# A change to a kernel

A Trainium2 kernel in Tile for eight cores. Each change is traced through the code before it is run; then its result is given, and at the end why.

## The inputs

From the reference program:

~~~python
kernel_name = 'mk_decoder_preln_d1_seqx_r2_07b9dd'
~~~

The reference program's inputs, by name, type and shape, before any split over the cores:

~~~text
x: bfloat16 [2, 2048, 512]
ctx_1024: bfloat16 [2, 154, 512]
L0_attn_w_qkv: bfloat16 [512, 1536]
L0_attn_proj_matrix: bfloat16 [16, 32, 128]
L0_attn_w_out: bfloat16 [512, 512]
L0_attn_b_out: bfloat16 [512]
L0_xattn_Wq: bfloat16 [512, 512]
L0_xattn_bq: bfloat16 [512]
L0_xattn_Wk: bfloat16 [512, 512]
L0_xattn_bk: bfloat16 [512]
L0_xattn_Wv: bfloat16 [512, 512]
L0_xattn_bv: bfloat16 [512]
L0_xattn_Wo: bfloat16 [512, 512]
L0_xattn_bo: bfloat16 [512]
L0_ffn_router_w: bfloat16 [512, 8]
L0_ffn_w_gate: bfloat16 [8, 512, 256]
L0_ffn_w_up: bfloat16 [8, 512, 256]
L0_ffn_w_down: bfloat16 [8, 256, 512]
L0_ffn_ws_gate: bfloat16 [512, 512]
L0_ffn_ws_up: bfloat16 [512, 512]
L0_ffn_ws_down: bfloat16 [512, 512]
~~~

## The kernel

This version passes the check below.

~~~python
from contextlib import ExitStack
import concourse.bass as bass
from concourse import mybir
F32 = mybir.dt.float32
BF16 = mybir.dt.bfloat16
AF = mybir.ActivationFunctionType
ALU = mybir.AluOpType
AX = mybir.AxisListType
GROUP = [list(range(8))]
T = 512
NT = 4
NH = 2
TH = T // NH
TPH = NT // NH
D = 512
KC = 4
H = 16
SK = 154
KP = 160
SCALE = 1.0 / (32.0 ** 0.5)
W4 = 15
def input_shard_spec():
    return {
        "x": ("core_a", ("core_b", "hbm"), None),
        "ctx_1024": ("core_a", None, None),
        "L0_xattn_Wk": (("core_b", "hbm"), None),
        "L0_xattn_Wv": (("core_b", "hbm"), None),
        "L0_xattn_bk": (("core_b", "hbm"),),
        "L0_xattn_bv": (("core_b", "hbm"),),
        "L0_xattn_Wq": (("core_a", "core_b", "hbm"), None),
        "L0_xattn_Wo": (("core_a", "core_b", "hbm"), None),
    }
def kernel(tc, ins, outs):
    nc = tc.nc
    out = outs[0]
    pid_v = nc.vector.partition_id()
    pid_g = nc.gpsimd.partition_id()
    with ExitStack() as st:
        wp = st.enter_context(tc.sbuf_pool(name="wp", bufs=1))
        sp = st.enter_context(tc.sbuf_pool(name="sp", bufs=1))
        tp = st.enter_context(tc.sbuf_pool(name="tp", bufs=2))
        pp = st.enter_context(tc.psum_pool(name="pp", bufs=4))
        def ps1(name, half):
            return pp.tile([128, 512], F32, name=name, tag="ps%d" % half)
        def pfb(name, half):
            return pp.tile([128, 8, 128], BF16, name=name, tag="ps%d" % half)
        def w4(name):
            return wp.tile([128, 4, 512], BF16, name=name, tag="w4", bufs=W4)
        def m8k(k, name, shape):
            return sp.tile([128] + shape, BF16, name=name, tag="m%d" % k, bufs=1)
        nc.scalar.preload_act_table_set("natural_log_exp_and_others")
        x_sb = wp.tile([128, NT, D], BF16, name="x_sb")
        xv = ins["x"][0].rearrange("(t p) d -> p t d", p=128)
        for t in range(NT):
            (nc.scalar if t % 2 else nc.sync).dma_start(out=x_sb[:, t, :], in_=xv[:, t, :])
        w_k, w_v, w_q = w4("w_k"), w4("w_v"), w4("w_q")
        wv = ins["L0_attn_w_qkv"].rearrange("(c p) o -> p c o", p=128)
        nc.sync.dma_start(out=w_k[:], in_=wv[:, :, 512:1024])
        def load_w(name, key, eng, after=None):
            t_ = w4(name)
            if after is not None:
                nc.gpsimd.tensor_copy(t_[0:1, 0, 0:1], after)
            eng.dma_start(out=t_[:], in_=ins[key].rearrange("(c p) o -> p c o", p=128))
            return t_
        eps5 = wp.tile([128, 1], F32, name="eps5")
        nc.vector.memset(eps5[:], 1e-5)
        eps8 = wp.tile([128, 1], F32, name="eps8")
        nc.vector.memset(eps8[:], 1e-8)
        ident = wp.tile([128, 128], BF16, name="ident")
        nc.gpsimd.memset(ident[:], 1.0)
        nc.gpsimd.affine_select(out=ident[:], in_=ident[:], pattern=[[-1, 128]], compare_op=ALU.is_equal,
                                fill=0.0, base=0, channel_multiplier=1)
        prc = wp.tile([128, 4, 128], BF16, name="prc")
        pv_ = ins["L0_attn_proj_matrix"].rearrange("(g j) d f -> j d g f", j=4)
        for j in range(4):
            nc.sync.dma_start(out=prc[32 * j:32 * j + 32, :, :], in_=pv_[j])
        nc.sync.dma_start(out=w_v[:], in_=wv[:, :, 1024:1536])
        pk1, pk2 = w4("pk1"), w4("pk2")
        ctx_sb, wkv_n, wqo_n = pk1[:, 0:2, :], pk1[:, 2:4, :], pk2[0:64, 0:2, :]
        nc.sync.dma_start(out=w_q[:], in_=wv[:, :, 0:512])
        nc.sync.dma_start(out=wkv_n[:, 0, :], in_=ins["L0_xattn_Wk"][:, :])
        nc.sync.dma_start(out=wkv_n[:, 1, :], in_=ins["L0_xattn_Wv"][:, :])
        nc.gpsimd.dma_start(out=ctx_sb[:, 0, :], in_=ins["ctx_1024"][0, 0:128, :])
        nc.gpsimd.dma_start(out=ctx_sb[0:26, 1, :], in_=ins["ctx_1024"][0, 128:154, :])
        nc.sync.dma_start(out=wqo_n[:, 0, :], in_=ins["L0_xattn_Wq"][:, :])
        nc.sync.dma_start(out=wqo_n[:, 1, :], in_=ins["L0_xattn_Wo"][:, :])
        wout = load_w("wout", "L0_attn_w_out", nc.sync)
        bq_r = wp.tile([128, 4], BF16, name="bq_r")
        bk_r = wp.tile([128, 1], BF16, name="bk_r")
        nc.gpsimd.dma_start(out=bq_r[:], in_=ins["L0_xattn_bq"].rearrange("(g p) -> p g", p=128))
        nc.gpsimd.dma_start(out=bk_r[:], in_=ins["L0_xattn_bk"][:].unsqueeze(1))
        brow = wp.tile([1, 3, D], BF16, name="brow")
        nc.gpsimd.dma_start(out=brow[:, 0, 0:128], in_=ins["L0_xattn_bv"][:].unsqueeze(0))
        for i, k in ((1, "L0_attn_b_out"), (2, "L0_xattn_bo")):
            nc.gpsimd.dma_start(out=brow[:, i, :], in_=ins[k][:].unsqueeze(0))
        rw = wp.tile([128, KC, 8], BF16, name="rw")
        nc.gpsimd.dma_start(out=rw[:], in_=ins["L0_ffn_router_w"].rearrange("(c p) e -> p c e", p=128))
        ones = wp.tile([128, 128], BF16, name="ones")
        nc.gpsimd.memset(ones[:], 1.0)
        onesT = wp.tile([128, 128], BF16, name="onesT")
        nc.gpsimd.memset(onesT[:], 0.0)
        for j in range(4):
            nc.gpsimd.memset(onesT[32 * j:32 * j + 26, 32 * j:32 * j + 32], 1.0)
        id4 = wp.tile([128, 4], BF16, name="id4")
        oneh = wp.tile([128, 4, 128], BF16, name="oneh")
        oneht = wp.tile([128, 4, 4, 32], BF16, name="oneht")
        nc.gpsimd.memset(oneht[:], 0.0)
        for j in range(4):
            nc.gpsimd.tensor_copy(id4[32 * j:32 * j + 32, :], ident[32 * j:32 * j + 32, 32 * j:32 * j + 4])
        nc.gpsimd.tensor_copy(oneh[:], id4[:].unsqueeze(2).to_broadcast([128, 4, 128]))
        for j in range(4):
            nc.gpsimd.tensor_copy(oneht[32 * j:32 * j + 32, :, j, 0:26],
                                  id4[32 * j:32 * j + 32, :].unsqueeze(2).to_broadcast([32, 4, 26]))
        nm_all = wp.tile([128, NT, 4, 32], BF16, name="nm_all")
        nc.gpsimd.memset(nm_all[:], 0.0)
        ctxT = wp.tile([128, KC, SK], BF16, name="ctxT")
        ctxR = wp.tile([128, KC, 4, 32], BF16, name="ctxR")
        nc.gpsimd.memset(ctxR[:], 0.0)
        ktl = wp.tile([128, 4, 4, 32], BF16, name="ktl")
        nc.gpsimd.memset(ktl[:], 0.0)
        PK, PV, PT_, PQ, PO, PN = 0, 154, 282, 410, 666, 922
        pay = wp.tile([128, PN], BF16, name="pay")
        nc.gpsimd.memset(pay[:, PT_:PQ], 0.0)
        nident = wp.tile([128, 128], BF16, name="nident")
        nc.gpsimd.tensor_scalar(out=nident[:], in0=ident[:], scalar1=-1.0, scalar2=None, op0=ALU.mult)
        def small(shape, name, half, bufs=2, dt=F32):
            return tp.tile([128] + shape, dt, name=name, tag="%s%d" % (name, half), bufs=bufs)
        def ln_tile(src, t, dst, eng, half):
            s6, mv, rs = small([6], "s6", half, 4), small([2], "mv", half, 4), small([1], "rs", half, 4)
            nc.vector.bn_stats(out=s6[:], in_=src[:, t, :])
            nc.vector.bn_aggr(out=mv[:], in_=s6[:])
            nc.scalar.activation(out=rs[:], in_=mv[:, 1:2], func=AF.Ln, bias=eps5[:])
            nc.scalar.activation(out=rs[:], in_=rs[:], func=AF.Exp, scale=-0.5)
            xh = small([D], "xh", half, dt=BF16)
            nc.vector.tensor_scalar(out=xh[:], in0=src[:, t, :], scalar1=mv[:, 0:1], scalar2=rs[:],
                                    op0=ALU.subtract, op1=ALU.mult)
            ps = pfb("psT", half)
            for c in range(KC):
                nc.tensor.transpose(out=ps[:, c, :], in_=xh[:, c * 128:(c + 1) * 128], identity=ident[:])
            if eng == 0:
                nc.scalar.copy(out=dst, in_=ps[:, 0:4, :])
            else:
                nc.vector.tensor_copy(dst, ps[:, 0:4, :])
        xT1 = w4("xT1")
        kT = w4("kT")
        for t in range(NT):
            ln_tile(x_sb, t, xT1[:, :, t * 128:(t + 1) * 128], 0, 1)
        def keys(hf):
            cs = slice(hf * TH, (hf + 1) * TH)
            for gp in range(2):
                ps = ps1("ps_k", 0)
                for i in range(2):
                    g = 2 * gp + i
                    for c in range(KC):
                        nc.tensor.matmul(ps[:, i * TH:(i + 1) * TH], w_k[:, c, g * 128:(g + 1) * 128], xT1[:, c, cs],
                                         start=c == 0, stop=c == KC - 1)
                o, i_ = kT[:, 2 * gp:2 * gp + 2, cs], ps[:].rearrange("p (g t) -> p g t", g=2)
                if gp == 0:
                    nc.vector.tensor_copy(o, i_)
                else:
                    nc.scalar.copy(out=o, in_=i_)
        keys(0)
        warm = wp.tile([128, 512], BF16, name="warm")
        nc.vector.memset(warm[:].bitcast(F32), 0.0)
        ps = ps1("ps_w", 0)
        for _ in range(16):
            nc.tensor.matmul(ps[:], warm[:, 0:128], warm[:], start=True, stop=True)
        va = sp.tile([128, NT, H, 33], BF16, name="va", tag="big", bufs=1)
        nc.gpsimd.memset(va[:, :, :, 32:33], 1.0)
        def elu1(ps, n, on_act, r, e):
            if on_act:
                nc.scalar.activation(out=r, in_=ps, func=AF.Relu)
            else:
                nc.vector.tensor_scalar(out=r, in0=ps, scalar1=0.0, scalar2=None, op0=ALU.max)
            nc.tensor.matmul(ps, nident[:], r, start=False, stop=True, skip_group_check=True)
            nc.scalar.activation(out=e, in_=ps, func=AF.Exp)
        kvp = [ps1("ps_kv", 1) for _ in range(2)]
        def kv_products(t, j, r, e):
            for n, feat in enumerate((r, e)):
                for g in range(4):
                    k = 4 * (g % 2) + j
                    nc.tensor.matmul(kvp[g // 2][:, 33 * k:33 * k + 33], feat[:, 128 * g:128 * g + 128], va[:, t, 4 * g + j, :],
                                     start=t == 0 and n == 0 and k == 0, stop=t == NT - 1 and n == 1, skip_group_check=True)
        def values(t):
            ps = ps1("ps_v", 1)
            for c in range(KC):
                nc.tensor.matmul(ps[:], xT1[:, c, t * 128:(t + 1) * 128], w_v[:, c, :], start=c == 0, stop=c == KC - 1)
            nc.scalar.copy(out=va[:, t, :, 0:32], in_=ps[:].rearrange("p (h d) -> p h d", h=H))
        pending = []
        for t in range(NT):
            if t == 2:
                keys(1)
            for jp in range(2):
                js = (2 * jp, 2 * jp + 1)
                pss = {j: ps1("ps_kf", 0) for j in js}
                for g in range(4):
                    for j in js:
                        r_ = slice(32 * j, 32 * j + 32)
                        nc.tensor.matmul(pss[j][:, g * 128:(g + 1) * 128], kT[r_, g, t * 128:(t + 1) * 128], prc[r_, g, :],
                                         start=g == 0, stop=False, tile_position=(32 * j, 0), skip_group_check=True)
                for j in js:
                    r = tp.tile([128, 512], BF16, name="eR", bufs=5)
                    e = tp.tile([128, 512], BF16, name="eE", bufs=5)
                    elu1(pss[j][:], j, False, r[:], e[:])
                    pending.append((t, j, r, e))
                if jp == 0:
                    values(t)
                while len(pending) > 2:
                    kv_products(*pending.pop(0))
        for p_ in pending:
            kv_products(*p_)
        kv_mine = sp.tile([128, 528], BF16, name="kv_mine")
        nc.vector.tensor_copy(kv_mine[:, 0:264], kvp[0][:, 0:264])
        nc.scalar.copy(out=kv_mine[:, 264:528], in_=kvp[1][:, 0:264])
        kv_all = m8k(0, "kv_all", [8, 528])
        with tc.collective(replica_groups=GROUP, shared_outs=[kv_all[:]], sems=1) as cc:
            (recv,) = cc.sems
            inc = cc.remote_dma_broadcast_einops(kv_all[:], kv_mine[:], remote_sem=recv, repeat="R p f -> S p R f")
            cc.wait_inc(recv, inc, acquire=[kv_all[:]])
        def idx(g, j):
            return g // 2 * 8 + j // 2 * 4 + j % 2 * 2 + g % 2
        def row_pairs(fn, name):
            for gp in range(2):
                for jp in range(2):
                    ps = ps2(name)
                    for i in range(2):
                        for b in range(2):
                            fn(2 * gp + i, 2 * jp + b, ps[:, b, i * TH:(i + 1) * TH])
                    yield gp * 8 + jp * 4, ps
        qT = w4("qT")
        for g in range(4):
            ps = ps1("ps_q", 1)
            for c in range(KC):
                nc.tensor.matmul(ps[:], w_q[:, c, g * 128:(g + 1) * 128], xT1[:, c, :], start=c == 0, stop=c == KC - 1)
            nc.scalar.copy(out=qT[:, g, :], in_=ps[:])
        qfs = [m8k(1, "qf0", [H, TH]), m8k(3, "qf1", [H, TH])]
        def qfeat(hf):
            qf = qfs[hf]
            pend = []
            def add(k, r, e):
                eng = nc.vector if hf == 0 else nc.gpsimd
                eng.tensor_tensor(out=qf[:, k:k + 2, :].rearrange("p a b -> p (a b)"), in0=r[:], in1=e[:], op=ALU.add)
            for gp in range(2):
                for jp in range(2):
                    js = (2 * jp, 2 * jp + 1)
                    pss = {j: ps1("ps_qf", hf) for j in js}
                    for i in range(2):
                        for j in js:
                            r = slice(32 * j, 32 * j + 32)
                            nc.tensor.matmul(pss[j][:, i * TH:(i + 1) * TH], prc[r, 2 * gp + i, :], qT[r, 2 * gp + i, hf * TH:(hf + 1) * TH],
                                             start=i == 0, stop=False, tile_position=(32 * j, 0), skip_group_check=True)
                    for j in js:
                        r = tp.tile([128, 512], BF16, name="eR", bufs=5)
                        e = tp.tile([128, 512], BF16, name="eE", bufs=5)
                        elu1(pss[j][:], j, False, r[:], e[:])
                        pend.append((gp * 8 + j * 2, r, e))
                        if len(pend) > 2:
                            add(*pend.pop(0))
                    yield
            for p_ in pend:
                add(*p_)
            yield
        x1 = sp.tile([128, NT, D], F32, name="x1")
        base = nc.vector.snap(pid_v & 4)
        kv = sp.tile([128, H, 33], BF16, name="kv")
        ksb = sp.tile([128, H, 32], BF16, name="ksb")
        def sum_kv():
            s01 = x1[:].rearrange("p a b -> p (a b)")[:, 0:1056].rearrange("p (a b) -> p a b", a=2)
            nc.vector.tensor_tensor(out=s01, in0=kv_all[:, bass.ds(base, 2), :], in1=kv_all[:, bass.ds(base + 2, 2), :], op=ALU.add)
            nc.vector.tensor_tensor(out=kv[:].rearrange("p h c -> p (h c)"), in0=s01[:, 0, :], in1=s01[:, 1, :], op=ALU.add)
            nc.vector.tensor_copy(ksb[:], kv[:, :, 32:33].to_broadcast([128, H, 32]))
        with tc.manual_schedule(engines={mybir.EngineType.DVE}):
            for n, _ in enumerate(qfeat(0)):
                if n == 2:
                    sum_kv()
        ps = pfb("psctx", 1)
        for c in range(KC):
            nc.tensor.transpose(out=ps[:, c, :], in_=ctx_sb[:, 0, c * 128:(c + 1) * 128], identity=ident[:])
            nc.tensor.transpose(out=ps[:, 4 + c, 0:26], in_=ctx_sb[0:26, 1, c * 128:(c + 1) * 128], identity=ident[0:26, 0:26])
        nc.scalar.copy(out=ctxT[:, :, 0:128], in_=ps[:, 0:4, :])
        nc.scalar.copy(out=ctxT[:, :, 128:154], in_=ps[:, 4:8, 0:26])
        for j in range(4):
            nc.gpsimd.tensor_copy(ctxR[:, :, j, 0:26], ctxT[:, :, 128:154])
        wkvT = pk2[:, 2:4, :].rearrange("p b (c f) -> p b c f", c=KC)
        ps = pfb("psw", 1)
        for b in range(2):
            for c in range(KC):
                nc.tensor.transpose(out=ps[:, 4 * b + c, :], in_=wkv_n[:, b, c * 128:(c + 1) * 128], identity=ident[:])
        nc.scalar.copy(out=wkvT.rearrange("p b c f -> p (b c f)"), in_=ps[:].rearrange("p b f -> p (b f)"))
        ps = pfb("psw", 1)
        for b in range(2):
            for c in range(KC):
                nc.tensor.transpose(out=ps[:, 4 * b + c, 0:64], in_=wqo_n[:, b, c * 128:(c + 1) * 128], identity=ident[0:64, 0:64])
        nc.scalar.copy(out=pay[:, PQ:PN].rearrange("p (b f) -> p b f", f=64), in_=ps[:, :, 0:64])
        bq_f = wp.tile([128, 4], F32, name="bq_f")
        bk_f = wp.tile([128, 1], F32, name="bk_f")
        nc.gpsimd.tensor_copy(bq_f[:], bq_r[:])
        nc.gpsimd.tensor_copy(bk_f[:], bk_r[:])
        ps = ps1("ps_xk", 1)
        for c in range(KC):
            nc.tensor.matmul(ps[:, 0:SK], wkvT[:, 0, c, :], ctxT[:, c, :], start=c == 0, stop=c == KC - 1)
        nc.scalar.activation(out=pay[:, PK:PK + SK], in_=ps[:, 0:SK], func=AF.Identity, bias=bk_f[:])
        ps = ps1("ps_xv", 1)
        for c in range(KC):
            nc.tensor.matmul(ps[:, 0:128], ctxT[:, c, 0:128], wkvT[:, 1, c, :], start=c == 0, stop=False)
        nc.tensor.matmul(ps[:, 0:128], ones[0:1, :], brow[:, 0, 0:128], start=False, stop=True)
        for c in range(KC):
            nc.tensor.matmul(ps[:, 128:256], ctxR[:, c].rearrange("p j i -> p (j i)"), wkvT[:, 1, c, :], start=c == 0, stop=False)
        nc.tensor.matmul(ps[:, 128:256], ones[0:1, :], brow[:, 0, 0:128], start=False, stop=True)
        nc.scalar.copy(out=pay[:, PV:PV + 128], in_=ps[:, 0:128])
        for j in range(4):
            nc.vector.tensor_copy(pay[32 * j:32 * j + 26, PT_ + 32 * j:PT_ + 32 * j + 32], ps[32 * j:32 * j + 26, 128 + 32 * j:160 + 32 * j])
        pay_all = sp.tile([128, 8, PN], BF16, name="pay_all", tag="big", bufs=1)
        with tc.manual_schedule(engines={mybir.EngineType.Pool}):
            with tc.collective(replica_groups=GROUP, shared_outs=[pay_all[:]], sems=1) as cc:
                (recv,) = cc.sems
                inc = cc.remote_dma_broadcast_einops(pay_all[:], pay[:], remote_sem=recv, repeat="R p f -> S p R f")
                cc.wait_inc(recv, inc, acquire=[pay_all[:]])
            base_g = nc.gpsimd.snap(pid_g & 4)
            kx = wp.tile([128, 4, SK], BF16, name="kx")
            vv = wp.tile([128, 4, 256], BF16, name="vv")
            wqT = w4("wqT")
            nc.gpsimd.tensor_copy(kx[:], pay_all[:, bass.ds(base_g, 4), PK:PK + SK])
            for j in range(4):
                nc.gpsimd.tensor_copy(ktl[32 * j:32 * j + 32, :, j, 0:26], kx[32 * j:32 * j + 32, :, 128:154])
            nc.gpsimd.tensor_copy(vv[:], pay_all[:, bass.ds(base_g, 4), PV:PV + 256])
            for c in range(KC):
                nc.gpsimd.tensor_copy(wqT[:, c, :].rearrange("p (r o) -> p r o", r=8), pay_all[:, :, PQ + 64 * c:PQ + 64 * c + 64])
            woT = [pay_all[:, :, PO + 64 * c:PO + 64 * c + 64] for c in range(KC)]
        gv = ins["L0_ffn_w_gate"].rearrange("e (c p) f -> p e c f", p=128)
        uv = ins["L0_ffn_w_up"].rearrange("e (c p) f -> p e c f", p=128)
        dv = ins["L0_ffn_w_down"].rearrange("(q e) (c p) d -> q p (e c) d", q=4, p=128)
        landed = kv_all[0:1, 7, 0:1]
        sg = load_w("sg", "L0_ffn_ws_gate", nc.sync, landed)
        su = load_w("su", "L0_ffn_ws_up", nc.sync, landed)
        wgu = []
        for e in range(8):
            w_ = wp.tile([128, 2, KC, 256], BF16, name="wgu%d" % e, tag="w4", bufs=W4)
            if e < 6:
                nc.gpsimd.tensor_copy(w_[0:1, 0, 0, 0:1], landed)
                nc.gpsimd.tensor_copy(w_[0:1, 1, 0, 0:1], landed)
            nc.sync.dma_start(out=w_[:, 0], in_=gv[:, e])
            nc.sync.dma_start(out=w_[:, 1], in_=uv[:, e])
            wgu.append(w_)
        sd = load_w("sd", "L0_ffn_ws_down", nc.sync)
        wd = []
        for q in range(4):
            w_ = w4("wd%d" % q)
            nc.sync.dma_start(out=w_[:], in_=dv[q])
            wd.append(w_)
        def normalise(dst, num, den, eps, half):
            dn = small([512], "dn", half)
            if eps:
                nc.scalar.activation(out=dn[:], in_=den[:], func=AF.Ln, bias=eps8[:])
            else:
                nc.scalar.activation(out=dn[:], in_=den[:], func=AF.Ln)
            nc.scalar.activation(out=dn[:], in_=dn[:], func=AF.Exp, scale=-1.0)
            nc.vector.tensor_tensor(out=dst, in0=num[:], in1=dn[:], op=ALU.mult)
        def project(aT, i, w, row, dst, res, half):
            ps = ps1("ps_o", half)
            nc.tensor.matmul(ps[:], ones[0:1, :], brow[:, row, :], start=True, stop=False)
            for g in range(4):
                nc.tensor.matmul(ps[:], aT[:, g, i * 128:(i + 1) * 128], w(g), start=False, stop=g == 3)
            nc.vector.tensor_tensor(out=dst, in0=ps[:], in1=res, op=ALU.add)
        HF = range(NH)
        S = [dict() for _ in HF]
        last_exp = [None]
        def st_attn(hf):
            aT = S[hf]["aT"] = sp.tile([128, 4, TH], BF16, name="aT", tag="aT%d" % hf, bufs=1)
            qf = qfs[hf]
            for gp in range(2):
                ps = [ps1("ps_at", hf) for _ in range(2)]
                for b in range(2):
                    for i in range(2):
                        for j in range(4):
                            g = 2 * gp + i
                            h = 4 * g + j
                            nc.tensor.matmul(ps[b][32 * j:32 * j + 32, i * TH:(i + 1) * TH], ksb[:, h, :] if b else kv[:, h, 0:32],
                                             qf[:, idx(g, j), :], start=True, stop=True, tile_position=(0, 32 * j))
                normalise(aT[:, 2 * gp:2 * gp + 2, :].rearrange("p a b -> p (a b)"), *ps, True, hf)
                yield
        def st_out1(hf):
            for i in range(TPH):
                t = hf * TPH + i
                project(S[hf]["aT"], i, lambda g: wout[:, g, :], 1, x1[:, t, :], x_sb[:, t, :], hf)
                yield
        def st_ln(hf):
            xT = S[hf]["xT"] = sp.tile([128, KC, TH], BF16, name="xTn", tag="xT%d" % hf, bufs=1)
            for i in range(TPH):
                ln_tile(x1, hf * TPH + i, xT[:, :, i * 128:(i + 1) * 128], i, hf)
                yield
        def st_q2(hf):
            q2 = S[hf]["q2"] = sp.tile([128, 4, TH], BF16, name="q2", tag="q2%d" % hf, bufs=1)
            xT2 = S[hf]["xT"]
            for gp in range(2):
                ps = ps1("ps_q2", hf)
                for i in range(2):
                    g = 2 * gp + i
                    for c in range(KC):
                        nc.tensor.matmul(ps[:, i * TH:(i + 1) * TH], wqT[:, c, g * 128:(g + 1) * 128], xT2[:, c, :], start=c == 0, stop=c == KC - 1)
                if gp == 0:
                    nc.vector.tensor_tensor(out=q2[:, 0:2, :], in0=ps[:].rearrange("p (g t) -> p g t", g=2),
                                            in1=bq_f[:, 0:2].unsqueeze(2).to_broadcast([128, 2, TH]), op=ALU.add)
                else:
                    for i in range(2):
                        g = 2 * gp + i
                        nc.scalar.activation(out=q2[:, g, :], in_=ps[:, i * TH:(i + 1) * TH], func=AF.Identity, bias=bq_f[:, g:g + 1])
                yield
        def st_max(hf):
            nmT = S[hf]["nmT"] = sp.tile([128, TH], BF16, name="nmT", tag="nmT%d" % hf, bufs=1)
            q2 = S[hf]["q2"]
            for i in range(TPH):
                t = hf * TPH + i
                for gp in range(2):
                    pss = [ps1("ps_s", hf) for _ in range(4)]
                    for k in range(2):
                        g = 2 * gp + k
                        for j in range(4):
                            r = slice(32 * j, 32 * j + 32)
                            nc.tensor.matmul(pss[j][:, k * SK:(k + 1) * SK], q2[r, g, i * 128:(i + 1) * 128], kx[r, g, 0:SK],
                                             start=True, stop=True, tile_position=(32 * j, 0))
                    for j in range(4):
                        nc.vector.tensor_reduce(out=nm_all[:, t, j, 2 * gp:2 * gp + 2],
                                                in_=pss[j][:, 0:308].rearrange("p (h k) -> p h k", h=2),
                                                axis=AX.X, op=ALU.max, negate=True)
                    yield
                pt = pfb("ps_nm", hf)
                nc.tensor.transpose(out=pt[:, 0, :], in_=nm_all[:, t].rearrange("p j r -> p (j r)"), identity=ident[:])
                nc.scalar.copy(out=nmT[:, i * 128:(i + 1) * 128], in_=pt[:, 0, :])
                yield
        def st_prob(hf):
            PT = S[hf]["PT"] = m8k(2 + hf, "PT%d" % hf, [H, TH])
            q2, nmT = S[hf]["q2"], S[hf]["nmT"]
            for gp in range(2):
                pss = [ps1("ps_st", hf) for _ in range(4)]
                for i in range(2):
                    g = 2 * gp + i
                    for j in range(4):
                        r = slice(32 * j, 32 * j + 32)
                        nc.tensor.matmul(pss[j][:, i * TH:(i + 1) * TH], kx[r, g, 0:128], q2[r, g, :], start=i == 0, stop=False,
                                         tile_position=(32 * j, 0), skip_group_check=True)
                for i in range(2):
                    g = 2 * gp + i
                    for j in range(4):
                        r = slice(32 * j, 32 * j + 32)
                        nc.tensor.matmul(pss[j][:, i * TH:(i + 1) * TH], oneh[r, g, :], nmT[r, :], start=False, stop=i == 1,
                                         tile_position=(32 * j, 0), skip_group_check=True)
                for j in range(4):
                    k = gp * 8 + j * 2
                    nc.scalar.activation(out=PT[:, k:k + 2, :].rearrange("p a b -> p (a b)"), in_=pss[j][:], func=AF.Exp, scale=SCALE)
                yield
            PTt = S[hf]["PTt"] = sp.tile([128, 4, TH], BF16, name="PTt", tag="PTt%d" % hf, bufs=1)
            for gp in range(2):
                ps = ps1("ps_stt", hf)
                for i in range(2):
                    g = 2 * gp + i
                    o = ps[:, i * TH:(i + 1) * TH]
                    nc.tensor.matmul(o, ktl[:, g].rearrange("p j i -> p (j i)"), q2[:, g, :], start=True, stop=False)
                    nc.tensor.matmul(o, oneht[:, g].rearrange("k j i -> k (j i)"), nmT[:], start=False, stop=True)
                nc.scalar.activation(out=PTt[:, 2 * gp:2 * gp + 2, :].rearrange("p a b -> p (a b)"), in_=ps[:], func=AF.Exp, scale=SCALE)
            yield
        def st_pv(hf):
            a2T = S[hf]["a2T"] = sp.tile([128, 4, TH], BF16, name="a2T", tag="aT%d" % hf, bufs=1)
            PT, PTt = S[hf]["PT"], S[hf]["PTt"]
            for gp in range(2):
                ps = [ps1("ps_pv", hf) for _ in range(2)]
                for b in range(2):
                    for i in range(2):
                        g = 2 * gp + i
                        nc.tensor.matmul(ps[b][:, i * TH:(i + 1) * TH], onesT[:] if b else vv[:, g, 128:256],
                                         PTt[:, g, :], start=i == 0, stop=False, skip_group_check=True)
                for b in range(2):
                    for i in range(2):
                        for j in range(4):
                            g = 2 * gp + i
                            h = 4 * g + j
                            nc.tensor.matmul(ps[b][32 * j:32 * j + 32, i * TH:(i + 1) * TH], ones[:, 0:32] if b else vv[:, g, 32 * j:32 * j + 32],
                                             PT[:, idx(g, j), :], start=False, stop=True, tile_position=(0, 32 * j), skip_group_check=True)
                normalise(a2T[:, 2 * gp:2 * gp + 2, :].rearrange("p a b -> p (a b)"), *ps, False, hf)
                yield
        def st_out2(hf):
            for i in range(TPH):
                t = hf * TPH + i
                project(S[hf]["a2T"], i, lambda g: woT[g], 2, x1[:, t, :], x1[:, t, :], hf)
                yield
        def st_router(hf):
            xT3 = S[hf]["xT"]
            wr = S[hf]["wr"] = sp.tile([128, TPH, 8], BF16, name="wr", tag="wr%d" % hf, bufs=1)
            for i in range(TPH):
                ps = ps1("ps_r", hf)
                for c in range(KC):
                    nc.tensor.matmul(ps[:, 0:8], xT3[:, c, i * 128:(i + 1) * 128], rw[:, c, :], start=c == 0, stop=c == KC - 1)
                m8 = small([8], "m8", hf)
                nmx = small([1], "nmx", hf)
                ex = small([8], "ex", hf)
                sm = small([1], "sm", hf)
                rc = small([1], "rc", hf)
                mk = small([8], "mk", hf)
                nc.vector.max(out=m8[:], in_=ps[:, 0:8])
                nc.vector.tensor_scalar(out=nmx[:], in0=m8[:, 0:1], scalar1=-1.0, scalar2=None, op0=ALU.mult)
                last_exp[0] = nc.scalar.activation(out=ex[:], in_=ps[:, 0:8], func=AF.Exp, bias=nmx[:], accum_out=sm[:])
                nc.vector.reciprocal(out=rc[:], in_=sm[:])
                nc.vector.tensor_scalar(out=mk[:], in0=ps[:, 0:8], scalar1=m8[:, 5:6], scalar2=rc[:], op0=ALU.is_ge, op1=ALU.mult)
                nc.vector.tensor_tensor(out=wr[:, i, :], in0=ex[:], in1=mk[:], op=ALU.mult)
                yield
        def st_wb(hf):
            wr = S[hf]["wr"]
            wb = S[hf]["wb"] = sp.tile([128, 8, TH], BF16, name="wb", tag="wb%d" % hf, bufs=1)
            for ep in range(4):
                ps = ps1("ps_wb", hf)
                for i in range(2):
                    for t in range(TPH):
                        c0 = i * TH + t * 128
                        nc.tensor.matmul(ps[:, c0:c0 + 128], wr[:, t, 2 * ep + i:2 * ep + i + 1].to_broadcast([128, 128]),
                                         ident[:], start=True, stop=True)
                o = wb[:, 2 * ep:2 * ep + 2, :].rearrange("p a b -> p (a b)")
                if ep % 2:
                    nc.vector.tensor_copy(o, ps[:])
                else:
                    nc.scalar.copy(out=o, in_=ps[:])
            yield
        NF = 20
        def lhs(ft, up):
            if ft < 4:
                w = su if up else sg
                return lambda c: w[:, c, ft * 128:(ft + 1) * 128]
            e, f = divmod(ft - 4, 2)
            return lambda c: wgu[e][:, up, c, f * 128:(f + 1) * 128]
        def up_mm(ps, ft, xT3):
            for b in range(2):
                lw = lhs(ft, b)
                for c in range(KC):
                    nc.tensor.matmul(ps[:, b * TH:(b + 1) * TH], lw(c), xT3[:, c, :], start=c == 0, stop=c == KC - 1)
        def silu(out, in_):
            i_ = nc.scalar.activation(out=out, in_=in_, func=AF.Silu)
            tc.add_manual_dep(i_.ins, last_exp[0].ins.name, mybir.DependencyInfo(mybir.DependencyClass.NoSync, mybir.DependencyReason.DATA),
                              reason="activation tables")
        def up_raw():
            gu = [m8k(k, "gu%d" % k, [8 if k < 2 else 4, 2, TH]) for k in range(3)]
            for ft in range(NF):
                ps = ps1("ps_gu", 0)
                up_mm(ps, ft, S[0]["xT"])
                o, i_ = gu[ft // 8][:, ft % 8], ps[:].rearrange("p (b t) -> p b t", b=2)
                if ft % 2:
                    nc.scalar.copy(out=o, in_=i_)
                else:
                    nc.vector.tensor_copy(o, i_)
            return gu
        def glu_raw(gu):
            wb = S[0]["wb"]
            for f0 in range(0, NF, 4):
                t_, k = gu[f0 // 8], f0 % 8
                g_, u_ = t_[:, k:k + 4, 0, :], t_[:, k:k + 4, 1, :]
                if f0 >= 4:
                    e = (f0 - 4) // 2
                    nc.vector.tensor_tensor(out=u_.rearrange("p (e f) t -> p e f t", f=2), in0=u_.rearrange("p (e f) t -> p e f t", f=2),
                                            in1=wb[:, e:e + 2, :].unsqueeze(2).to_broadcast([128, 2, 2, TH]), op=ALU.mult)
                silu(g_, g_)
                nc.vector.tensor_tensor(out=g_, in0=g_, in1=u_, op=ALU.mult)
            return lambda ft, i: gu[ft // 8][:, ft % 8, 0, i * 128:(i + 1) * 128]
        def up_glu():
            xT3, wb = S[1]["xT"], S[1]["wb"]
            hh = sp.tile([128, NF, TH], BF16, name="hh1", tag="big", bufs=1)
            for q in range(NF // 2):
                s = tp.tile([128, 2, TH], BF16, name="silu")
                ps = [ps1("ps_gu", 1), ps1("ps_gu", 1)]
                for f in range(2):
                    up_mm(ps[f], 2 * q + f, xT3)
                    silu(s[:, f, :], ps[f][:, 0:TH])
                if q >= 2:
                    s2 = tp.tile([128, 2, TH], BF16, name="silu_w")
                    nc.gpsimd.tensor_tensor(out=s2[:], in0=s[:], in1=wb[:, q - 2:q - 1, :].to_broadcast([128, 2, TH]), op=ALU.mult)
                    s = s2
                for f in range(2):
                    nc.vector.tensor_tensor(out=hh[:, 2 * q + f, :], in0=ps[f][:, TH:2 * TH], in1=s[:, f, :], op=ALU.mult)
            return lambda ft, i: hh[:, ft, i * 128:(i + 1) * 128]
        outv = out[:].flatten_outer_dims().rearrange("(r t p) d -> t p r d", r=8, t=NT)
        def down(hf, i, h, c0=0, c1=D):
            t = hf * TPH + i
            ps = ps1("ps_y", 0)
            for ft in range(NF):
                w = sd[:, ft, c0:c1] if ft < 4 else wd[(ft - 4) // 4][:, (ft - 4) % 4, c0:c1]
                nc.tensor.matmul(ps[:, 0:c1 - c0], h(ft, i), w, start=ft == 0, stop=ft == NF - 1)
            y = tp.tile([128, c1 - c0], BF16, name="y%d" % (c1 - c0), bufs=2 if c1 - c0 == D else 4)
            nc.vector.tensor_tensor(out=y[:], in0=ps[:, 0:c1 - c0], in1=x1[:, t, c0:c1], op=ALU.add)
            return t, c0, c1, y
        def send(ys):
            yall = [m8k(3, "yall%d" % t, [8, D]) if c1 - c0 == D else wp.tile([128, 8, 256], BF16, name="yall%d_%d" % (t, c0), tag="w4", bufs=W4)
                    for t, c0, c1, _ in ys]
            with tc.collective(replica_groups=GROUP, shared_outs=[a[:] for a in yall], sems=len(ys)) as cc:
                incs = [cc.remote_dma_broadcast_einops(a[:], y[3][:], remote_sem=s, repeat="R p f -> S p R f")
                        for a, y, s in zip(yall, ys, cc.sems)]
                for a, inc, s in zip(yall, incs, cc.sems):
                    cc.wait_inc(s, inc, acquire=[a[:]])
            for a, (t, c0, c1, y) in zip(yall, ys):
                nc.sync.dma_start(out=outv[t][:, :, c0:c1], in_=a[:])
        def chain(hf):
            for stage in (st_attn, st_out1, st_ln, st_q2, st_max, st_prob, st_pv, st_out2, st_ln, st_router, st_wb):
                for _ in stage(hf):
                    pass
        chain(0)
        for _ in qfeat(1):
            pass
        chain(1)
        h0 = glu_raw(up_raw())
        send([down(0, 0, h0)])
        send([down(0, 1, h0)])
        h1 = up_glu()
        send([down(1, i, h1, c0, c0 + 256) for i in range(2) for c0 in (0, 256)])
~~~

## The check

Each version is built for the chip and then run in the instruction-level simulator with its race detector on. The run must end, and the outputs must be finite and agree with the reference within bounds. A version can fail by a data race, a semaphore race, a deadlock, NaN or inf, wrong values, a read of memory that it has not written, or a refusal by the build. The simulator fills memory that was never written with NaN and refuses most reads of bytes that still belong to an earlier tile. Tile gives a tile its slot at its first write; tiles of one tag take their slots in the order in which the code first writes them, while other ready work may be reordered; a deadlock over slots is found when the kernel is built. The race detector takes semaphore waits and drains, with what follows from them, as order. Queue order serves between TensorE's matmuls and transposes, except in the row-tile case below; on another engine it does not order a compute instruction's write after an earlier compute instruction's read, whatever the distance. It also counts as data races, when nothing orders them, two engines on one PSUM bank and 32-partition quadrant, reads included; two matmuls from different row tiles of one tiling mode into one bank and quadrant; and two Pool instructions in which different Q7 cores both read or both write the same 16 partitions, the cores being counted from each operand's start partition. A wait on an engine's compute instruction covers its earlier compute instructions. Most reads of SBUF or PSUM bytes last written under another tensor's name are refused, padding included.

## Change 1, to the kernel above

~~~diff
--- before.py
+++ after.py
@@ -64,8 +64,15 @@
             return t_
         eps5 = wp.tile([128, 1], F32, name="eps5")
         nc.vector.memset(eps5[:], 1e-5)
+        none1 = wp.tile([128, 1], F32, name="none1")
+        nc.vector.memset(none1[:], -1.0)
         eps8 = wp.tile([128, 1], F32, name="eps8")
         nc.vector.memset(eps8[:], 1e-8)
+        warm = wp.tile([128, 512], BF16, name="warm")
+        nc.vector.memset(warm[:].bitcast(F32), 0.0)
+        ps = ps1("ps_w", 0)
+        for _ in range(12):
+            nc.tensor.matmul(ps[:], warm[:, 0:128], warm[:], start=True, stop=True)
         ident = wp.tile([128, 128], BF16, name="ident")
         nc.gpsimd.memset(ident[:], 1.0)
         nc.gpsimd.affine_select(out=ident[:], in_=ident[:], pattern=[[-1, 128]], compare_op=ALU.is_equal,
@@ -121,8 +128,10 @@
         PK, PV, PT_, PQ, PO, PN = 0, 154, 282, 410, 666, 922
         pay = wp.tile([128, PN], BF16, name="pay")
         nc.gpsimd.memset(pay[:, PT_:PQ], 0.0)
-        nident = wp.tile([128, 128], BF16, name="nident")
-        nc.gpsimd.tensor_scalar(out=nident[:], in0=ident[:], scalar1=-1.0, scalar2=None, op0=ALU.mult)
+        one1 = wp.tile([128, 512], BF16, name="one1")
+        nc.gpsimd.memset(one1[:], 0.0)
+        for j in range(4):
+            nc.gpsimd.memset(one1[32 * j:32 * j + 1, :], 1.0)
         def small(shape, name, half, bufs=2, dt=F32):
             return tp.tile([128] + shape, dt, name=name, tag="%s%d" % (name, half), bufs=bufs)
         def ln_tile(src, t, dst, eng, half):
@@ -160,27 +169,21 @@
                 else:
                     nc.scalar.copy(out=o, in_=i_)
         keys(0)
-        warm = wp.tile([128, 512], BF16, name="warm")
-        nc.vector.memset(warm[:].bitcast(F32), 0.0)
-        ps = ps1("ps_w", 0)
-        for _ in range(16):
-            nc.tensor.matmul(ps[:], warm[:, 0:128], warm[:], start=True, stop=True)
         va = sp.tile([128, NT, H, 33], BF16, name="va", tag="big", bufs=1)
         nc.gpsimd.memset(va[:, :, :, 32:33], 1.0)
-        def elu1(ps, n, on_act, r, e):
-            if on_act:
-                nc.scalar.activation(out=r, in_=ps, func=AF.Relu)
-            else:
-                nc.vector.tensor_scalar(out=r, in0=ps, scalar1=0.0, scalar2=None, op0=ALU.max)
-            nc.tensor.matmul(ps, nident[:], r, start=False, stop=True, skip_group_check=True)
-            nc.scalar.activation(out=e, in_=ps, func=AF.Exp)
+        def plus1(ps, j):
+            r_ = slice(32 * j, 32 * j + 32)
+            nc.tensor.matmul(ps, one1[r_, 0:128], one1[r_, :], start=True, stop=False, tile_position=(32 * j, 0), skip_group_check=True)
+        def elu1(ps, f):
+            e = tp.tile([128, 512], BF16, name="eE", bufs=5)
+            nc.scalar.activation(out=e[:], in_=ps, func=AF.Exp, bias=none1[:])
+            nc.vector.scalar_tensor_tensor(out=f, in0=e[:], scalar=1.0, in1=ps, op0=ALU.min, op1=ALU.max)
         kvp = [ps1("ps_kv", 1) for _ in range(2)]
-        def kv_products(t, j, r, e):
-            for n, feat in enumerate((r, e)):
-                for g in range(4):
-                    k = 4 * (g % 2) + j
-                    nc.tensor.matmul(kvp[g // 2][:, 33 * k:33 * k + 33], feat[:, 128 * g:128 * g + 128], va[:, t, 4 * g + j, :],
-                                     start=t == 0 and n == 0 and k == 0, stop=t == NT - 1 and n == 1, skip_group_check=True)
+        def kv_products(t, j, feat):
+            for g in range(4):
+                k = 4 * (g % 2) + j
+                nc.tensor.matmul(kvp[g // 2][:, 33 * k:33 * k + 33], feat[:, 128 * g:128 * g + 128], va[:, t, 4 * g + j, :],
+                                 start=t == 0 and k == 0, stop=t == NT - 1, skip_group_check=True)
         def values(t):
             ps = ps1("ps_v", 1)
             for c in range(KC):
@@ -193,16 +196,17 @@
             for jp in range(2):
                 js = (2 * jp, 2 * jp + 1)
                 pss = {j: ps1("ps_kf", 0) for j in js}
+                for j in js:
+                    plus1(pss[j][:], j)
                 for g in range(4):
                     for j in js:
                         r_ = slice(32 * j, 32 * j + 32)
                         nc.tensor.matmul(pss[j][:, g * 128:(g + 1) * 128], kT[r_, g, t * 128:(t + 1) * 128], prc[r_, g, :],
-                                         start=g == 0, stop=False, tile_position=(32 * j, 0), skip_group_check=True)
+                                         start=False, stop=g == 3, tile_position=(32 * j, 0), skip_group_check=True)
                 for j in js:
-                    r = tp.tile([128, 512], BF16, name="eR", bufs=5)
-                    e = tp.tile([128, 512], BF16, name="eE", bufs=5)
-                    elu1(pss[j][:], j, False, r[:], e[:])
-                    pending.append((t, j, r, e))
+                    f = tp.tile([128, 512], BF16, name="eF", bufs=5)
+                    elu1(pss[j][:], f[:])
+                    pending.append((t, j, f))
                 if jp == 0:
                     values(t)
                 while len(pending) > 2:
@@ -236,30 +240,21 @@
         qfs = [m8k(1, "qf0", [H, TH]), m8k(3, "qf1", [H, TH])]
         def qfeat(hf):
             qf = qfs[hf]
-            pend = []
-            def add(k, r, e):
-                eng = nc.vector if hf == 0 else nc.gpsimd
-                eng.tensor_tensor(out=qf[:, k:k + 2, :].rearrange("p a b -> p (a b)"), in0=r[:], in1=e[:], op=ALU.add)
             for gp in range(2):
                 for jp in range(2):
                     js = (2 * jp, 2 * jp + 1)
                     pss = {j: ps1("ps_qf", hf) for j in js}
+                    for j in js:
+                        plus1(pss[j][:], j)
                     for i in range(2):
                         for j in js:
                             r = slice(32 * j, 32 * j + 32)
                             nc.tensor.matmul(pss[j][:, i * TH:(i + 1) * TH], prc[r, 2 * gp + i, :], qT[r, 2 * gp + i, hf * TH:(hf + 1) * TH],
-                                             start=i == 0, stop=False, tile_position=(32 * j, 0), skip_group_check=True)
+                                             start=False, stop=i == 1, tile_position=(32 * j, 0), skip_group_check=True)
                     for j in js:
-                        r = tp.tile([128, 512], BF16, name="eR", bufs=5)
-                        e = tp.tile([128, 512], BF16, name="eE", bufs=5)
-                        elu1(pss[j][:], j, False, r[:], e[:])
-                        pend.append((gp * 8 + j * 2, r, e))
-                        if len(pend) > 2:
-                            add(*pend.pop(0))
+                        k = gp * 8 + j * 2
+                        elu1(pss[j][:], qf[:, k:k + 2, :].rearrange("p a b -> p (a b)"))
                     yield
-            for p_ in pend:
-                add(*p_)
-            yield
         x1 = sp.tile([128, NT, D], F32, name="x1")
         base = nc.vector.snap(pid_v & 4)
         kv = sp.tile([128, H, 33], BF16, name="kv")
@@ -271,7 +266,7 @@
             nc.vector.tensor_copy(ksb[:], kv[:, :, 32:33].to_broadcast([128, H, 32]))
         with tc.manual_schedule(engines={mybir.EngineType.DVE}):
             for n, _ in enumerate(qfeat(0)):
-                if n == 2:
+                if n == 3:
                     sum_kv()
         ps = pfb("psctx", 1)
         for c in range(KC):
@@ -351,11 +346,10 @@
         def normalise(dst, num, den, eps, half):
             dn = small([512], "dn", half)
             if eps:
-                nc.scalar.activation(out=dn[:], in_=den[:], func=AF.Ln, bias=eps8[:])
+                nc.scalar.activation(out=dn[:], in_=den[:], func=AF.Identity, bias=eps8[:])
             else:
-                nc.scalar.activation(out=dn[:], in_=den[:], func=AF.Ln)
-            nc.scalar.activation(out=dn[:], in_=dn[:], func=AF.Exp, scale=-1.0)
-            nc.vector.tensor_tensor(out=dst, in0=num[:], in1=dn[:], op=ALU.mult)
+                nc.scalar.copy(out=dn[:], in_=den[:])
+            nc.vector.tensor_tensor(out=dst, in0=num[:], in1=dn[:], op=ALU.divide)
         def project(aT, i, w, row, dst, res, half):
             ps = ps1("ps_o", half)
             nc.tensor.matmul(ps[:], ones[0:1, :], brow[:, row, :], start=True, stop=False)
~~~

### Trace

1. Hunks in order.
 - `none1` is a [128,1] F32 tile set to -1.0. `warm` and its PSUM tile `ps_w` (tag ps0) move ahead of `ident`, with 12 matmuls in place of 16.
 - `nident` goes. `one1` [128,512] BF16 comes: zero, with rows 0, 32, 64, 96 set to 1.
 - `elu1` becomes one Exp plus one `scalar_tensor_tensor`. `plus1` is new. `kv_products` takes one feature.
 - The key loop writes `eF` (5 slots) where it wrote `eR`. `eE` keeps 5.
 - `qfeat` loses `add` and its pending list, and yields 4 times.
 - `sum_kv` runs at n == 3 where it ran at n == 2.
 - `normalise` copies the denominator to `dn` and divides.

2. Is the algebra equal? The old feature was relu(x) + exp(min(x,0)). `plus1` multiplies `one1[r_, 0:128]` by `one1[r_, :]`. Of the 32 contraction rows only row 32j is one, so every one of 128x512 outputs is 1.0. The data matmuls add x, so ps = x+1. ACT gives e = exp(ps-1) = exp(x), and DVE gives max(min(e,1), ps). For x = 2: max(1,3) = 3, old value 2+1. For x = -1: max(0.368, 0) = 0.368, old value 0+0.368. At x = 0 both give 1. Since exp(x) >= x+1, the two agree everywhere up to bf16 rounding. An overflow of e would need x above about 88, which normalised inputs through a projection make unlikely, and the min would bring it back to 1.

3. Do the written bits let x add? `plus1` has start=True over columns 0:512, the whole bank: it clears the bits, writes 1 and sets them all. The later matmuls have start=False, g = 0..3 at 128 columns or i = 0..1 at 256, so each column gets exactly one add on a set bit. The stop flag on the last block alone has no effect on the data, as the Trainium skill's PSUM page states for last_mm.

4. Can two row tiles meet in one bank? `plus1(pss[j][:], j)` uses row tile 32j, and the data matmuls into `pss[j]` use `tile_position=(32 * j, 0)`, the same one. j and j+1 hold separate tiles, hence separate banks. When a slot goes from one j to another, the old tile was read by ACT and DVE after its last matmul, and its release waits for those readers.
 `ps_w` has no reader: its 12 full-array matmuls are followed in that slot by a row-tiled tile. The 128-row and 32-row matmuls are not of one tiling mode, and TensorE matmuls complete in program order, so this is closed.

5. Two engines on one bank: ACT reads ps for e, and DVE reads ps with `in0=e[:]`. DVE cannot start before e is written, so their reads do not overlap. The removed `nident` matmul waited on relu, and nothing else leaned on that wait.

6. Operand rules of `scalar_tensor_tensor`: in0 is SBUF bf16, in1 is PSUM fp32, out is SBUF bf16. One PSUM tensor input is allowed, and the hang rule about two SBUF inputs does not apply. The immediate 1.0 is fp32. The bias `none1[:]` is a per-partition F32 operand written by the memset before its first reader.

7. Who writes `one1` before the first `plus1`? A Pool memset of all 128 partitions, then four one-partition memsets at 0, 32, 64, 96. Cores counted from the start partition put core 0 on partition 32, which core 2 zeroed. Program order on Pool would not order these. Both are ordinary tile writes that overlap, so Tile records write-after-write and emits the semaphore wait. The TensorE read waits on the writers too.

8. `kv_products`: start needs t == 0 and k == 0, so j = 0 with g = 0 (bank kvp[0]) and g = 2 (kvp[1]). Pending order puts (0,0) first. Then g = 1, k = 4 in kvp[0] finds clear bits and overwrites; j = 1, k = 1 likewise. At t = 3 all accumulate. Each bank uses columns 0:264, and the copies read exactly 0:264. Each region gets 4 adds of the summed feature where it had 8 of the two parts.

9. Slots: `eF` in the key loop. After trip t=0, jp=0 pending holds 2; jp=1 makes 4, and two are popped. Every later trip peaks at 4, under 5. `eE` is freed by the same DVE instruction that makes f. So no cycle appears.

10. The manual DVE order: `qfeat(0)` yields at n = 0, 1, 2, 3, so `if n == 3` does fire once, after all eight DVE feature writes. `kv` and `ksb` are thus written before `st_attn` reads them. The scratch `s01` in `x1` comes before `st_out1` writes `x1`. The features need `qT`, `prc`, `one1` and ps0 banks, none of which waits on `sum_kv`.
 `qf0` (m1) and `qf1` (m3) have all 16 index rows written: k = 8gp + 2j, two rows each, giving 0,2,4,6,8,10,12,14.

11. `normalise`: ACT copies den out of its own bank into `dn`, adding 1e-8 by Identity bias when eps is set; the bias form is that of the `pay` projection. DVE then divides num (PSUM) by `dn` (SBUF F32). den is a sum of positive features or of exponentials, so it is not zero. The result equals num·exp(-ln den). Is `ALU.divide` legal on `tensor_tensor`? The Trainium skill names a hardware DIVIDE in VectorE's ALU, used by the reciprocal, but does not say that this instruction accepts it; no printed line refuses it. This stays a small doubt.

12. Space: `one1` over `nident` adds 768 bytes, `none1` some 32, and `eF` replaces `eR` at equal size. A sum of all pools comes to about 201,300 of roughly 212,990 bytes. `warm` is only moved, and its memset precedes its matmuls. PSUM stays at 4+4 banks.

13. Weighing: no certain fault was found. The riskiest new access is DVE's read of ps after ACT's, closed by `in0=e[:]`; next is the row-tiled `plus1`, closed by the shared `tile_position=(32 * j, 0)`. The remaining doubt is whether the build takes divide. The forecast is a pass.

Verdict before the run: it passes the check (chance of passing: 84 in 100).

### Result

The version produced NaN or inf.

~~~text
concourse.bass_interp.WorkerFailure: Worker process crashed during simulation: 1 (exit code 1), 2 (exit code 1), 3 (exit code 1), 4 (exit code 1), 5 (exit code 1), 6 (exit code 1), 7 (exit code 1), 8 (exit code 1)
Worker 1 raised bass_rust.NonfiniteError: dt.float32@ps_kf_293_set:[[512, 128], [1, 512]]_acted has 7 nonfinite elements, 0.01068115234375%
(The other workers' errors are in this exception's `raised`, and on stderr.)
~~~

## Trying a fix

The message names an activation result of `ps_kf`, so the Exp in `elu1` as the key loop calls it. It counts 7 nonfinite values in a 128x512 tile, and 7/65536 is the printed 0.01068%. Scattered values point to overflow, not to unwritten PSUM. The changed line takes exp(ps-1) = exp(x) of the unclamped x, which leaves fp32 above about 88.7. Step 2 weighs this, but calls it unlikely and relies on the later min, which acts only after the infinity exists. The old code subtracted relu(x) first, so its exponent stayed near or below zero. The repair must bound Exp's input: min(x+1, 1), kept in F32 so negative exponents are not rounded. Inside `elu1` this also covers `qfeat`, which has the same slip.

~~~diff
--- before.py
+++ after.py
@@ -177,5 +177,7 @@
         def elu1(ps, f):
             e = tp.tile([128, 512], BF16, name="eE", bufs=5)
-            nc.scalar.activation(out=e[:], in_=ps, func=AF.Exp, bias=none1[:])
+            m = tp.tile([128, 512], F32, name="eM", bufs=2)
+            nc.vector.tensor_scalar(out=m[:], in0=ps, scalar1=1.0, scalar2=None, op0=ALU.min)
+            nc.scalar.activation(out=e[:], in_=m[:], func=AF.Exp, bias=none1[:])
             nc.vector.scalar_tensor_tensor(out=f, in0=e[:], scalar=1.0, in1=ps, op0=ALU.min, op1=ALU.max)
         kvp = [ps1("ps_kv", 1) for _ in range(2)]
~~~

With m at most 1, Exp sees at most 0 and gives at most about 1; max(e, x+1) still gives x+1 for positive x and exp(x) for negative x. Only DVE now reads the feature banks. `eM` adds 4096 bytes, about 205,400 of 212,990, and its slots free in program order. The build already took divide; its values in `normalise` and later races, not yet reached, are the remaining risk. Chance of passing: 87 in 100.

The patched version stopped with an error in the simulator.

~~~text
concourse.bass_interp.WorkerFailure: Worker process crashed during simulation: 1 (exit code 1), 2 (exit code 1), 3 (exit code 1), 4 (exit code 1), 5 (exit code 1), 6 (exit code 1), 7 (exit code 1), 8 (exit code 1)
Worker 1 raised NotImplementedError: DVE TensorTensor wait:S[Activation_88]>=57 out=[dt.bfloat16@aT_844_set:[[1024, 128], [1, 512]]] in=[dt.float32@ps_at_845_set:[[512, 128], [1, 512]], dt.float32@dn_863_set:[[512, 128], [1, 512]]] op=AluOpType.divide  update:S[DVE_88]++1 layer=timed_kernel: divide has no VectorE implementation on trn2 (neuron-cc rejects it); use GpSimd
(The other workers' errors are in this exception's `raised`, and on stderr.)
~~~

### A second try, on top of the first

The first fault is gone: the run passed the feature code without a nonfinite value and reached `normalise`, where a second fault that the first one hid now shows. The simulator refuses a DVE TensorTensor with op divide, reading the PSUM tile `ps_at` and the F32 tile `dn` and writing `aT`, because divide has no VectorE implementation on trn2. Change 1 set it off by putting `op=ALU.divide` where a multiply stood; step 11 left this as a small doubt. The message's GpSimd is no way out, since `num` is in PSUM, which that engine cannot access. The repair must supply 1/`dn` and multiply. `nc.vector.reciprocal` is already used in `st_router`, so it keeps the change's plain denominator copy instead of restoring Ln and Exp. Both calls of `normalise` are mended; no other line divides.

~~~diff
--- before.py
+++ after.py
@@ -352,5 +352,6 @@
             else:
                 nc.scalar.copy(out=dn[:], in_=den[:])
-            nc.vector.tensor_tensor(out=dst, in0=num[:], in1=dn[:], op=ALU.divide)
+            nc.vector.reciprocal(out=dn[:], in_=dn[:])
+            nc.vector.tensor_tensor(out=dst, in0=num[:], in1=dn[:], op=ALU.mult)
         def project(aT, i, w, row, dst, res, half):
             ps = ps1("ps_o", half)
~~~

Both instructions exist on VectorE. The reciprocal works in place on the F32 tile `dn`, element for element, and the multiply has one PSUM input, as before the change. Denominators are positive, so 1/`dn` stays finite. No space or slot is added, and Tile orders copy, reciprocal and multiply through `dn`. What remains is the untested rest of the kernel after the first attention stage, which change 1 leaves alone. Chance of passing: 92 in 100.

The patched version passed the check.

The passed run confirms both patches together, without a chip run. They cure both faults; `elu1` gives up its single VectorE pass, and `normalise` its single divide. Corrections: "Scattered values" is a guess, as no position is printed. "which change 1 leaves alone" is false: `qfeat(1)` and `st_pv`'s `normalise` come later and are changed, so the second run need not have passed all "the feature code".

## Why change 1 failed

The check fails a version by NaN or inf, and the first message names an activation's result, not an output. So Exp's own argument has to be bounded; a min applied to Exp's result comes too late. Before the change the `nident` matmul gave that bound, up to the bf16 rounding of `r`.

The second rule comes from the second message: the op `divide` of a TensorTensor has no VectorE implementation on trn2, and neuron-cc rejects it. Before the change `normalise` used Ln, Exp and a multiply.

On a chip only the checker objects: an overflowed or saturated e is brought to 1 by the min, and the max then yields x+1, the right feature (not run).

The trace in hindsight. Step 2 met the place and dismissed it: "An overflow of e would need x above about 88, which normalised inputs through a projection make unlikely, and the min would bring it back to 1." The first half assumed a scale that no printed line gives. x passes through two matrices, `w_k` and `prc`, and only the input of the first is normalised. The second half looked at the final feature, while the check also fails on inf on the way.

The removed line `nc.tensor.matmul(ps, nident[:], r, start=False, stop=True, skip_group_check=True)` showed the bound being lost.

Step 13 then left this one out of its risks. It did keep step 11's doubt about `ALU.divide`, but only as whether the build takes it. The build did; the simulator refused the instruction when it reached it. A DIVIDE inside the ALU, used by the reciprocal, does not make divide an op of `tensor_tensor`; the patched version uses `nc.vector.reciprocal` and a multiply.

To carry over. When a rewrite moves a clamp from before an Exp to after it, bound the Exp's own argument from printed lines. Under a check that rejects inf on the way, a later min does not excuse the overflow. And an op that the build takes may still be missing on its engine: prefer a form that a passing version already runs there.
